# A change to a kernel

A Trainium2 kernel in raw Bass. Each change is traced through the code before it is run; then its result is given, and at the end why.

## The inputs

The reference program's inputs, by name, type and shape:

~~~text
x: float32 [4, 512, 128]
ctx_1024: float32 [4, 154, 128]
mask_BxS2_ff1: float32 [4, 154]
mask_Bx1xSxS2_ff0: float32 [4, 1, 512, 154]
L0_xattn_wq: float32 [128, 128]
L0_xattn_wk: float32 [128, 128]
L0_xattn_wv: float32 [128, 128]
L0_xattn_wo: float32 [128, 128]
L0_xattn_bo: float32 [128]
L0_xattn_ln_gamma: float32 [128]
L0_xattn_ln_beta: float32 [128]
L1_xattn_sa_wq: float32 [128, 128]
L1_xattn_sa_bq: float32 [128]
L1_xattn_sa_wk: float32 [128, 128]
L1_xattn_sa_bk: float32 [128]
L1_xattn_sa_wv: float32 [128, 128]
L1_xattn_sa_bv: float32 [128]
L1_xattn_sa_wo: float32 [128, 128]
L1_xattn_sa_bo: float32 [128]
L1_xattn_ca_wq: float32 [128, 128]
L1_xattn_ca_bq: float32 [128]
L1_xattn_ca_wk: float32 [128, 128]
L1_xattn_ca_bk: float32 [128]
L1_xattn_ca_wv: float32 [128, 128]
L1_xattn_ca_bv: float32 [128]
L1_xattn_ca_wo: float32 [128, 128]
L1_xattn_ca_bo: float32 [128]
L1_xattn_ln1_g: float32 [128]
L1_xattn_ln1_b: float32 [128]
L1_xattn_ln2_g: float32 [128]
L1_xattn_ln2_b: float32 [128]
L1_xattn_ln3_g: float32 [128]
L1_xattn_ln3_b: float32 [128]
L1_xattn_router_w: float32 [128, 8]
L1_xattn_router_b: float32 [8]
L1_xattn_e_w1: float32 [8, 128, 512]
L1_xattn_e_b1: float32 [8, 512]
L1_xattn_e_w2: float32 [8, 512, 128]
L1_xattn_e_b2: float32 [8, 128]
L2_xattn_ln1_g: float32 [128]
L2_xattn_ln1_b: float32 [128]
L2_xattn_ln2_g: float32 [128]
L2_xattn_ln2_b: float32 [128]
L2_xattn_ln3_g: float32 [128]
L2_xattn_ln3_b: float32 [128]
L2_xattn_a1_wq: float32 [128, 128]
L2_xattn_a1_wk: float32 [128, 128]
L2_xattn_a1_wv: float32 [128, 128]
L2_xattn_a1_wo: float32 [128, 128]
L2_xattn_a1_bo: float32 [128]
L2_xattn_a2_wq: float32 [128, 128]
L2_xattn_a2_wk: float32 [128, 128]
L2_xattn_a2_wv: float32 [128, 128]
L2_xattn_a2_wo: float32 [128, 128]
L2_xattn_a2_bo: float32 [128]
L2_xattn_ff_w1: float32 [128, 1024]
L2_xattn_ff_b1: float32 [1024]
L2_xattn_ff_w2: float32 [512, 128]
L2_xattn_ff_b2: float32 [128]
L2_xattn_d_q1: float32 [1]
L2_xattn_d_k1: float32 [1]
L2_xattn_d_v1: float32 [1]
L2_xattn_d_w1: float32 [1]
L2_xattn_d_q2: float32 [1]
L2_xattn_d_k2: float32 [1]
L2_xattn_d_v2: float32 [1]
L2_xattn_d_w2: float32 [1]
L3_xattn_ln1_w: float32 [128]
L3_xattn_ln2_w: float32 [128]
L3_xattn_Wq: float32 [128, 1024]
L3_xattn_Wk: float32 [128, 256]
L3_xattn_Wv: float32 [128, 256]
L3_xattn_Wo: float32 [1024, 128]
L3_xattn_Wgate: float32 [128, 512]
L3_xattn_Wup: float32 [128, 512]
L3_xattn_Wdown: float32 [512, 128]
~~~

## The kernel

This version passes the check below. Parts that the changes do not touch are left out, as marked.

~~~python
import concourse.bass as bass
import numpy as np
from concourse import mybir
from contextlib import ExitStack
B, TOKENS, CTX, D = 4, 512, 154, 128
P = 128
HEADS, HD = 16, 8
TILES = TOKENS // P
CTX_TAIL = CTX - P
GQ_HEADS, KV_HEADS, GQ_HD = 16, 4, 64
EXPERTS, FF = 8, 512
CH = FF // P
ROUND = 1.5 * 2.0 ** 23
HALF_ROUND = 1024.0
LOWEST = -1.0e30
STEPS = HEADS * 2
COLS = ["L1_xattn_sa_bq", "L1_xattn_sa_bk", "L1_xattn_ca_bq", "L1_xattn_ca_bk",
        "L0_xattn_ln_gamma", "L0_xattn_ln_beta", "L1_xattn_ln1_g", "L1_xattn_ln1_b", "L1_xattn_ln2_g",
        "L1_xattn_ln2_b", "L2_xattn_ln1_g", "L2_xattn_ln1_b", "L2_xattn_ln2_g", "L2_xattn_ln2_b",
        "L2_xattn_ln3_g", "L2_xattn_ln3_b", "L3_xattn_ln1_w", "L3_xattn_ln2_w"]
ROWS = ["L1_xattn_sa_bv", "L1_xattn_ca_bv", "L0_xattn_bo", "L1_xattn_sa_bo", "L1_xattn_ca_bo", "L2_xattn_a1_bo", "L2_xattn_a2_bo", "L2_xattn_ff_b2",
        "L0_xattn_ln_gamma", "L0_xattn_ln_beta", "L1_xattn_ln1_g", "L1_xattn_ln1_b", "L1_xattn_ln2_g",
        "L1_xattn_ln2_b", "L1_xattn_ln3_g", "L1_xattn_ln3_b"]
STEPS_SIZES = ["L2_xattn_d_q1", "L2_xattn_d_k1", "L2_xattn_d_v1", "L2_xattn_d_w1",
               "L2_xattn_d_q2", "L2_xattn_d_k2", "L2_xattn_d_v2", "L2_xattn_d_w2"]
class Attention:
    def __init__(self, index, name, cross, bias=False, masked=False, quant=0, causal=False, grouped=False):
        self.index, self.name, self.cross, self.bias, self.masked = index, name, cross, bias, masked
        self.quant, self.causal, self.grouped = quant, causal, grouped
        self.base = index * STEPS
        self.hT = (1, 2, 3, 5, 6, 8)[index]
        self.quant_base = (index - 3) * STEPS
        self.exact = index < 3
        self.lag = 3 if quant else 2
        if self.exact:
            self.steps = [(p, h) for h in range(HEADS) for p in range(2)]
        else:
            self.steps = [(p, h) for p in range(2) for h in range(HEADS)]
    def keys(self, p):
        return CTX if self.cross else (2 * P * (p + 1) if self.causal else TOKENS)
    def key_tiles(self, p):
        n = self.keys(p)
        return [(k, min(P, n - k * P)) for k in range((n + P - 1) // P)]
    def chunks(self, p):
        t, per = self.key_tiles(p), (4 if self.quant else 2)
        return [t[i:i + per] for i in range(0, len(t), per)]
    def units(self):
        out = []
        for g in range(GROUPS):
            if self.cross:
                out.append((g, None, [(1, 0, 0)]))
                out += [(g, h, [(0, 0, 0)]) for h in range(4 * g, 4 * g + 4)]
            else:
                for h in range(4 * g, 4 * g + 4):
                    out += [(g, h, [(0, 0, 0)]), (g, h, [(1, P, 0), (3, 3 * P, 3 * P)]), (g, h, [(2, 2 * P, 0)])]
        return out
GROUPS = HEADS // 4
Q_TERMS = [0, 0, 1, 0, 2, 1, 1, 2]
K_TERMS = [0, 1, 0, 2, 0, 1, 2, 1]
STACK = len(Q_TERMS) * HD
ATTNS = [Attention(0, "L0", cross=True, masked=True),
         Attention(1, "L1 self", cross=False, bias=True, causal=True),
         Attention(2, "L1 cross", cross=True, bias=True),
         Attention(3, "L2 self", cross=False, quant=1),
         Attention(4, "L2 cross", cross=True, quant=2),
         Attention(5, "L3", cross=True, masked=True, grouped=True)]
UNITS = {a.index: a.units() for a in ATTNS[:3]}
UNIT_BASE = {0: 0, 1: len(UNITS[0]), 2: len(UNITS[0]) + len(UNITS[1])}
ACT_STACKS = HEADS - 2
def columns(pieces):
    k, q, at = pieces[-1]
    return at + TOKENS - q
def count_chunks():
    number, copied, n, by = {}, [], 0, {"act": 0, "dve": 0}
    for a in ATTNS[3:]:
        for i, (p, _) in enumerate(a.steps):
            number[a.index, i] = list(range(n, n + len(a.chunks(p))))
            for _ in a.chunks(p):
                who = "act" if n % 2 and not a.quant else "dve"
                by[who] += 1
                copied.append((who, by[who]))
                n += 1
    return number, copied
CHUNK, COPIED = count_chunks()
POST_NORMS = ["L0_xattn_ln_gamma", "L1_xattn_ln1_g", "L1_xattn_ln2_g", "L1_xattn_ln3_g"]
POST_BIAS = ["L0_xattn_ln_beta", "L1_xattn_ln1_b", "L1_xattn_ln2_b", "L1_xattn_ln3_b"]
HT_SCALE = {2: "L0_xattn_ln_gamma", 3: "L1_xattn_ln1_g", 4: "L1_xattn_ln2_g", 5: "L2_xattn_ln1_g",
            6: "L2_xattn_ln2_g", 7: "L2_xattn_ln3_g", 8: "L3_xattn_ln1_w", 9: "L3_xattn_ln2_w"}
HT_BIAS = {2: "L0_xattn_ln_beta", 3: "L1_xattn_ln1_b", 4: "L1_xattn_ln2_b", 5: "L2_xattn_ln1_b",
           6: "L2_xattn_ln2_b", 7: "L2_xattn_ln3_b"}
SUM_BIAS = {1: "L0_xattn_bo", 2: "L1_xattn_sa_bo", 3: "L1_xattn_ca_bo", 5: "L2_xattn_a1_bo", 6: "L2_xattn_a2_bo",
            7: "L2_xattn_ff_b2"}
def build(nc, io, out):
    fp32, bf16, fp16, u32 = mybir.dt.float32, mybir.dt.bfloat16, mybir.dt.float16, mybir.dt.uint32
    ALU, ACT, AX = mybir.AluOpType, mybir.ActivationFunctionType, mybir.AxisListType
    ctx = ExitStack()
    with ctx:
        def sb(name, shape, dt=fp32):
            return ctx.enter_context(nc.sbuf_tensor(name, shape, dt))
        def sem(name):
            return ctx.enter_context(nc.semaphore(name))
        ident = sb("ident", [P, P])
        ident_half = sb("ident_half", [P, P], fp16)
        ident_bf = sb("ident_bf", [P, P], bf16)
        causalT = sb("causalT", [P, P], bf16)
        causal = sb("causal", [P, 2 * P], bf16)
# ... lines 107 to 154 left out
        mask_add = sb("mask_add", [P, TILES, CTX])
        k4_codes = sb("k4_codes", [P, 4, TOKENS], bf16)
        gq_qT = sb("gq_qT", [P, GQ_HEADS // 2, TOKENS])
        gq_o = sb("gq_o", [P, TILES, GQ_HEADS * GQ_HD])
# ... lines 159 to 171 left out
        top_rows = gq_v[:, :, :].rearrange("p a b -> p (a b)").bitcast(bf16).rearrange("p (a q) -> p a q", a=2)
        ones = sb("ones", [P, 4, P], bf16)
        ones_tail = sb("ones_tail", [P, 4, 32], bf16)
        v_wide = sb("v_wide", [P, TILES, 2, HEADS // 2 * (P + HD)])
# ... lines 176 to 189 left out
        turn = place.rearrange("p (a q) -> p a q", a=2)
        pT = k4_codes[:, :, :].rearrange("p a b -> p (a b)").bitcast(fp32).rearrange("p (a b q) -> p a b q", a=2, b=2)
        place = gq_o[:, 2:4, :].rearrange("p a b -> p (a b)").bitcast(bf16)
        pT_codes = place[:, 0:4 * TOKENS].rearrange("p (a b q) -> p a b q", a=2, b=TILES)
# ... lines 194 to 215 left out
        score = [ctx.enter_context(nc.psum_tensor(f"score{i}", [P, 2, 512], fp32)) for i in range(2)]
        trans = [ctx.enter_context(nc.psum_tensor(f"trans{i}", [P, 512], fp32)) for i in range(2)]
        acc = ctx.enter_context(nc.psum_tensor("acc", [P, 512], fp32))
        misc = ctx.enter_context(nc.psum_tensor("misc", [P, 512], fp32))
# ... lines 220 to 222 left out
        def one_bank(i, j):
            return score[i % 2][:, 0, j * CTX:(j + 1) * CTX]
# ... lines 225 to 308 left out
        def whole(t):
            return t[tuple(slice(None) for _ in t.shape)]
        def col(name):
            n = COLS.index(name)
            return cols[:, n:n + 1]
        def row_all(name):
            return rows[:, ROWS.index(name):ROWS.index(name) + 1, :].to_broadcast([P, TILES, D])
# ... lines 316 to 318 left out
        SEQUENCE_LOADS = 10
        def load_sequence(sp, one, arrived):
            col_dram = io["mask_BxS2_ff1"][one, :].rearrange("a k -> k a")
            for dst, src in [(x[:, :, :], x_dram[one, :, :, :].rearrange("a p t d -> p (a t) d")),
                             (ctx_in[:, 0, :], io["ctx_1024"][one, 0:P, :].rearrange("a p d -> p (a d)")),
                             (ctx_in[0:CTX_TAIL, 1, :], io["ctx_1024"][one, P:CTX, :].rearrange("a p d -> p (a d)")),
                             (pad_rep[:, :],
                              io["mask_BxS2_ff1"][one, :].rearrange("a k -> (a k)").partition_broadcast(P)),
                             (mask_add[:, :, :], mask_dram[one, :, :, :].rearrange("a p t k -> p (a t) k")),
                             (pad_col[:, 0:1], col_dram[0:P, :])] +\
                            [(pad_col[32 * j:32 * j + CTX_TAIL, 1:2], col_dram[P:CTX, :]) for j in range(4)]:
                sp.dma_start(dst, src).then_inc(arrived, 16)
        with nc.Block() as once:
# ... lines 332 to 337 left out
            for a, pre in enumerate(["L0_xattn_", "L1_xattn_sa_", "L1_xattn_ca_", "L2_xattn_a1_", "L2_xattn_a2_"]):
                for n, w in enumerate(["wq", "wk", "wv", "wo"]):
                    loads.append((attn_w[a][:, n, :], io[pre + w]))
            late_loads = [(e_b2, io["L1_xattn_e_b2"]), (e_w1, io["L1_xattn_e_w1"].rearrange("e d f -> d e f")),
                          (e_w2, io["L1_xattn_e_w2"].rearrange("e (c p) d -> p e c d", p=P)),
                          (ff_w1, io["L2_xattn_ff_w1"]),
                          (ff_w2, io["L2_xattn_ff_w2"].rearrange("(c p) d -> p c d", p=P)),
                          (gq_wv, io["L3_xattn_Wv"]), (gq_wo, io["L3_xattn_Wo"].rearrange("(c p) d -> p c d", p=P)),
                          (w_gate, io["L3_xattn_Wgate"]), (w_up, io["L3_xattn_Wup"]),
                          (w_down, io["L3_xattn_Wdown"].rearrange("(c p) d -> p c d", p=P))]
            late_weights = 16 * len(late_loads)
            @once.scalar
            def _(act):
                act.wait_ge(weights_in, 16 * len(loads))
                for dst, src in late_loads:
                    act.dma_start(whole(dst), src).then_inc(late_weights_in, 16)
            @once.sync
            def _(sp):
                for dst, src in loads:
                    sp.dma_start(dst if isinstance(dst, bass.AP) else whole(dst), src).then_inc(weights_in, 16)
                sp.wait_ge(ctx_in_cleared, 1)
                load_sequence(sp, bass.ds(0, 1), first_in)
                sp.wait_ge(first_in, SEQUENCE_LOADS * 16)
            @once.gpsimd
            def _(pool):
                nc.gpsimd.memset(ones[:, :, :], 0.0)
                nc.gpsimd.memset(ctx_in[:, :, :], 0.0)
                nc.gpsimd.memset(k4_codes[:, :, :], 0.0)
                nc.gpsimd.memset(pad_col[:, :], 1.0).then_inc(ctx_in_cleared, 1)
                nc.gpsimd.memset(gq_kT[:, :, :, :], 0.0)
                nc.gpsimd.memset(k_stack_ctx[:, :, :], 0.0)
                nc.gpsimd.memset(ctxT_tail4[:, :, :], 0.0)
                nc.gpsimd.memset(top_cols[:, :, :, :, :], 0.0)
                nc.gpsimd.memset(v_wide[:, :, :, :], 0.0).then_inc(cleared, 1)
                nc.gpsimd.memset(v_tail[:, :, :], 0.0).then_inc(cleared, 1)
                nc.gpsimd.memset(ones_tail[:, :, :], 0.0).then_inc(cleared, 1)
                pool.wait_ge(cleared, 3)
                wide = v_wide[:, :, :, :].rearrange("p t g (h c) -> p (t g) h c", c=P + HD)
                nc.gpsimd.memset(wide[:, :, :, P // 2:P // 2 + HD], 1.0)
            @once.vector
            def _(dve):
                for side, terms in (("q", Q_TERMS), ("k", K_TERMS)):
                    ins = nc.vector.memset(select[side][:, :, :], 0.0)
                ins.then_inc(select_cleared, 1)
                dve.wait_ge(weights_in, 16 * len(loads))
                dve.wait_ge(select_cleared, 1)
                dve.wait_ge(cleared, 3)
                for j in range(4):
                    nc.vector.memset(ones[32 * j:32 * j + 3, j, :], 1.0)
                    nc.vector.memset(ones_tail[32 * j:32 * j + 3, j, 0:CTX_TAIL], 1.0)
                for h in range(HEADS):
                    rows_h = slice(32 * (h % 4), 32 * (h % 4) + CTX_TAIL)
                    at = P // 2 + HD * (h % (HEADS // 2))
                    nc.vector.memset(v_tail[rows_h, h // 4, at:at + HD], 1.0)
                which = logits[:, :, :].rearrange("p a b -> p (a b)")
                nc.vector.tensor_reduce(which, ident[:, :].rearrange("p (c w) -> p w c", w=32), axis=AX.X, op=ALU.add)\
                    .then_inc(select_cleared, 1)
                dve.wait_ge(select_cleared, 2)
                for side, terms in (("q", Q_TERMS), ("k", K_TERMS)):
                    for n, part in enumerate(terms):
                        for two in range(2):
                            r = slice(32 * part, 32 * part + 32)
                            dst = select[side][r, two, :].rearrange("p (s n d) -> p s n d", s=2, d=HD)[:, :, n, :]
                            nc.vector.tensor_copy(
                                dst, which[r, 16 * two:16 * two + 16].rearrange("p (s d) -> p s d", d=HD))
                nc.vector.tensor_copy(ident_half[:, :], ident[:, :])
                nc.vector.tensor_copy(ident_bf[:, :], ident[:, :])
                nc.vector.tensor_copy(causal[:, :], causal_f[:, :])
                nc.vector.tensor_copy(causalT[:, :], causalT_f[:, :])
                nc.vector.memset(minus_half[:, :], -0.5).then_inc(out_written, 16)
                nc.vector.reciprocal(inv_sizes[:, :], sizes[:, :])
                for n, name in enumerate(["L1_xattn_sa_bq", "L1_xattn_ca_bq"]):
                    nc.vector.tensor_scalar(q_bias[:, n:n + 1], col(name), float(HD) ** -0.5, None, ALU.mult)
                for n in range(2):
                    q, k, vv, w = (sizes[:, 4 * n + i:4 * n + i + 1] for i in range(4))
                    nc.vector.tensor_scalar(exp_scale[:, n:n + 1], q, k, float(HD) ** -0.5, ALU.mult, ALU.mult)
                    nc.vector.tensor_scalar(out_scale[:, n:n + 1], vv, w, None, ALU.mult)
                half = GQ_HD // 2
                wq3 = gq_wq[:, :].rearrange("p (h d) -> p h d", d=GQ_HD)
                wqr = gq_wq_rot[:, :].rearrange("p (h d) -> p h d", d=GQ_HD)
                nc.vector.tensor_scalar(wqr[:, :, 0:half], wq3[:, :, half:], -1.0, None, ALU.mult)
                nc.vector.tensor_copy(wqr[:, :, half:], wq3[:, :, 0:half])
                wk3 = gq_wk_raw[:, :].rearrange("p (h d) -> p h d", d=GQ_HD)
                for twin in range(2):
                    nc.vector.tensor_copy(gq_wk[:, :, twin, :], wk3)
                    nc.vector.tensor_scalar(gq_wk_rot[:, :, twin, 0:half], wk3[:, :, half:], -1.0, None, ALU.mult)
                    nc.vector.tensor_copy(gq_wk_rot[:, :, twin, half:], wk3[:, :, 0:half])
        def copy_chunk(copy, s, c, tiles):
            full = [k for k, m in tiles if m == P]
            if full:
                ins = copy(pT[:, s % 2, full[0]:full[-1] + 1, :],
                           trans[c % 2][:, 0:2 * P * len(full)].rearrange("p (k q) -> p k q", q=2 * P))
            if len(full) < len(tiles):
                at = 2 * P * len(full)
                ins = copy(pT[0:CTX_TAIL, s % 2, tiles[-1][0], :], trans[c % 2][0:CTX_TAIL, at:at + 2 * P])
            return ins
        with nc.Fori(0, B) as b:
          with nc.Block() as block:
            @block.sync
            def _(sp):
                for a in ATTNS[:3]:
                    for n, side in enumerate("kq"):
                        sp.wait_ge(parts_ready, 2 * a.index + n + 1)
                        m = CTX if side == "k" and a.cross else TOKENS
                        for g in range(2, GROUPS):
                            for part in range(3):
                                sp.dma_start(fours[side][32 * part:32 * part + 32, g, 0:m],
                                             parts[side][32 * g:32 * g + 32, part, 0:m]).then_inc(four_moved[g], 16)
                sp.wait_ge(normed_ready, 9)
                sp.wait_ge(resid_ready, 8)
                load_sequence(sp, bass.ds((b + 1) % B, 1), next_in)
                sp.wait_ge(summed, 5)
                sp.dma_start(out_dram[bass.ds(b, 1), :, :, :].rearrange("a p t d -> p (a t) d"), y[:, :, :])\
                    .then_inc(out_written, 16)
                sp.wait_ge(next_in, SEQUENCE_LOADS * 16)
            @block.tensor
            def _(pe):
                def raise_tiles(src):
                    for t in range(TILES):
                        ins = nc.tensor.transpose(misc[:, t * P:(t + 1) * P], src[:, t, :], ident[:, :])
                    return ins
                def keep_clock(n):
                    for _ in range(n):
                        nc.tensor.matmul(trans[1][:, :], ident_bf[:, :], k4_codes[:, 0, :], start=True, stop=True)
                def raise_context(src, bank):
                    nc.tensor.transpose(bank[:, 0:P], src[:, 0, :], ident[:, :])
                    return nc.tensor.transpose(bank[:, P:CTX], src[0:CTX_TAIL, 1, :], ident[0:CTX_TAIL, 0:CTX_TAIL])
                def raise_normed(n):
                    pe.wait_ge(normed_ready, n)
                    raise_tiles(normed).then_inc(normedT_raised, 1)
                def project(a):
                    w = attn_w[a.index]
                    kv, n = (ctxT, CTX) if a.cross else (hT, TOKENS)
                    pe.wait_ge(hT_ready, a.hT)
                    def queries():
                        nc.tensor.matmul(misc[:, :], w[:, 0, :], hT[:, :], start=True, stop=True).then_inc(q_raised, 1)
                    if a.quant:
                        queries()
                    nc.tensor.matmul((trans[0] if a.exact else acc)[:, 0:n], w[:, 1, :], kv[:, 0:n], start=True, stop=True)\
                        .then_inc(k_raised, 1)
                    if a.exact:
                        queries()
                    if a.exact and a.cross:
                        nc.tensor.matmul(acc[:, 0:D], kv[:, 0:P], w[:, 2, :], start=True, stop=True)
                        ins = nc.tensor.matmul(acc[:, D:2 * D], ctxT_tail4[:, :, :].rearrange("p a k -> p (a k)"),
                                               w[:, 2, :], start=True, stop=True)
                    else:
                        bank = acc if a.exact else score[1][:, 1, :]
                        for k, m in a.key_tiles(1):
                            ins = nc.tensor.matmul(bank[0:m, k * D:(k + 1) * D], kv[:, k * P:k * P + m], w[:, 2, :],
                                                   start=True, stop=True)
                    ins.then_inc(v_raised, 1)
                    if a.exact:
                        keep_clock(0)
                def stack(a, n):
                    side, c, m = "kq"[n % 2], n // 2, CTX if n % 2 == 0 and a.cross else TOKENS
                    if n in (0, 4):
                        pe.wait_ge(four_ready, 2 * a.index + n // 4 + 1)
                    if n in (8, 12):
                        pe.wait_ge(four_moved[n // 4], 6 * 16 * (a.index + 1))
                    if n >= 6:
                        pe.wait_ge(stacked["act"], ACT_STACKS * a.index + n - 3)
                    bank = up_bank[n] if n < 4 else trans[n % 2]
                    nc.tensor.matmul(bank[:, 0:m], select[side][0:96, c % 2, :], fours[side][0:96, c // 2, 0:m],
                                     start=True, stop=True).then_inc(select_raised, 1)
                def scores(a, i):
                    p, h = a.steps[i]
                    n = a.keys(p)
                    if a.exact and i == 0:
                        pe.wait_ge(stacked["dve"], 2 * (a.index + 1))
                    if a.exact and i % 8 == 0:
                        pe.wait_ge(stacked["act"], ACT_STACKS * a.index + 2 + i // 2)
                    if i >= 2:
                        pe.wait_ge(top_ready if a.masked or a.exact else probs_ready, (a.base if a.masked or a.exact else a.quant_base) + i - 1)
                    for j in range(2):
                        t = 2 * p + j
                        dst = one_bank(i, j) if a.grouped else score[i % 2][:, j, 0:n]
                        if a.grouped:
                            q, k = gq_qT[:, h // 2, :], gq_kT[:, h % 2, h // (GQ_HEADS // KV_HEADS), :]
                        elif a.exact:
                            r = STACK * (h % 2)
                            q, k = q_stack[r:r + STACK, h // 2, :], (k_stack_ctx if a.cross else k_stack)[r:r + STACK, h // 2, :]
                        else:
                            r = 32 * (h // 4)
                            q, k = qT_codes[r:r + 32, :], k4_codes[r:r + 32, h % 4, :]
                        ins = nc.tensor.matmul(dst, q[:, t * P:(t + 1) * P], k[:, 0:n], start=True, stop=not a.causal)
                        if a.causal:
                            hidden = 2 * P if j == 0 else P
                            ins = nc.tensor.matmul(score[i % 2][:, j, n - hidden:n], ident_bf[:, :],
                                                   causal[:, 0:hidden], start=False, stop=True)
                    ins.then_inc(scores_ready, 1)
                def raise_tops(a, g):
                    pe.wait_ge(top_split, GROUPS * a.index + g + 1)
                    if g:
                        pe.wait_ge(top_rows_ready, GROUPS * a.index + g)
                    for t in range(TILES):
                        ins = nc.tensor.transpose(misc[:, :].bitcast(bf16)[:, t * P:(t + 1) * P],
                                                  top_cols[:, g % 2, t, :, :].rearrange("p j c -> p (j c)"),
                                                  ident_bf[:, :])
                    ins.then_inc(top_raised, 1)
                def scores_transposed(a, u):
# ... lines 539 to 544 left out
                    if u == 0 or UNITS[a.index][u - 1][0] != g:
                        pe.wait_ge(top_rows_ready, GROUPS * a.index + g + 1)
                    bank = trans[u % 2]
                    for k, q0, c0 in pieces:
                        n = TOKENS - q0
                        for j in (range(4) if head is None else [head % 4]):
# ... lines 551 to 555 left out
                            else:
                                dst = bank[:, c0:c0 + n]
                                keys = (k_stack_ctx if a.cross else k_stack)[r:r + STACK, h // 2, k * P:(k + 1) * P]
                                one = ones[:, j, :]
                            nc.tensor.matmul(dst, keys, q_stack[r:r + STACK, h // 2, q0:TOKENS], start=True, stop=False)
                            if a.causal:
                                nc.tensor.matmul(bank[:, c0:c0 + P], ident_bf[:, :], causalT[:, :],
                                                 start=False, stop=False)
                            ins = nc.tensor.matmul(dst, one, top_rows[:, g % 2, q0:TOKENS],
                                                   start=False, stop=True)
                    ins.then_inc(scoresT_ready, 1)
                def weigh_transposed(a, u):
# ... lines 568 to 608 left out
                def transposes(a, i):
# ... lines 610 to 614 left out
                    for c, tiles in zip(CHUNK[a.index, i], a.chunks(p)):
# ... lines 616 to 618 left out
                        for slot, (k, m) in enumerate(tiles):
                            for j in range(2):
                                at = slice((2 * slot + j) * P, (2 * slot + j + 1) * P)
                                if a.quant:
                                    ins = nc.tensor.transpose(trans[c % 2][:, :].bitcast(fp16)[0:m, at],
                                                              codes[:, i % 2, j, k * P:k * P + m], ident_half[:, :])
                                else:
                                    ins = nc.tensor.transpose(trans[c % 2][0:m, at],
                                                              probs[:, i % 2, j, k * P:k * P + m], ident[:, :])
                        ins.then_inc(chunk_raised, 1)
# ... lines 629 to 648 left out
                def grouped_out(s):
                    k = s // 2
                    pe.wait_ge(o_step_ready, s + 1)
                    if k:
                        pe.wait_ge(oT_ready, 2 + k)
                    p, c = k // 8, k % 8
                    for j in range(2):
                        ins = nc.tensor.transpose(out_bank[:, j * P:(j + 1) * P],
                                                  gq_o[:, 2 * p + j, c * P:(c + 1) * P], ident[:, :])
                    ins.then_inc(oT_raised, 1)
                    if k:
                        grouped_wo(k - 1)
                def grouped_wo(k):
                    p, c = k // 8, k % 8
                    pe.wait_ge(oT_ready, 2 + k + 1)
                    for j in range(2):
                        ins = nc.tensor.matmul(wo_bank[:, (2 * p + j) * D:(2 * p + j + 1) * D],
                                               gq_oT[:, c, (2 * p + j) * P:(2 * p + j + 1) * P], gq_wo[:, c, :],
                                               start=(k == 0 and j == 0), stop=(k == GQ_HEADS - 1 and j == 1))
                    if k == GQ_HEADS - 1:
                        ins.then_inc(wo_ready, 1)
                def attend(a):
                    if a.grouped:
                        pe.wait_ge(gq_q_ready, GQ_HEADS // 2)
                    else:
                        pe.wait_ge(q_ready, a.index - 2)
                    pe.wait_ge(k_ready, a.index - 2)
                    pe.wait_ge(v_ready, a.index - 2)
                    for i in range(STEPS + a.lag + (4 if a.grouped else 1)):
                        if i < STEPS:
                            scores(a, i)
                        if 0 <= i - a.lag < STEPS:
                            transposes(a, i - a.lag)
                        if a.lag < i <= STEPS + a.lag:
                            weigh(a, i - a.lag - 1)
                        if a.grouped and i >= a.lag + 4 and (i - a.lag) % 2:
                            grouped_out(i - a.lag - 4)
                def project_out(a):
                    if a.exact:
                        keep_clock(0)
                    else:
                        pe.wait_ge(o_ready, a.index - 2)
                        raise_tiles(o).then_inc(oT_raised, 1)
                        pe.wait_ge(oT_ready, a.index - 2)
                    for t in range(TILES):
                        if a.exact:
                            pe.wait_ge(halves_ready, 5 * a.index + 2 + t)
                        ins = nc.tensor.matmul(acc_t[:, t, :], oT[:, t * P:(t + 1) * P], attn_w[a.index][:, 3, :],
                                               start=True, stop=True)
                    ins.then_inc(wo_ready, 1)
                    keep_clock(0)
                def ups(w, c, bank):
                    return nc.tensor.matmul(bank, w[:, c * P:(c + 1) * P], hT[:, :], start=True, stop=True)
                def downs(bank, h, w):
                    for t in range(TILES):
                        for c in range(CH):
                            ins = nc.tensor.matmul(bank[:, t * D:(t + 1) * D], h[:, c, t * P:(t + 1) * P], w[:, c, :],
                                                   start=(c == 0), stop=(c == CH - 1))
                    return ins
                def experts():
                    pe.wait_ge(late_weights_in, late_weights)
                    pe.wait_ge(hT_ready, 4)
                    for t in range(TILES):
                        ins = nc.tensor.matmul(misc[:, t * EXPERTS:(t + 1) * EXPERTS], hT[:, t * P:(t + 1) * P],
                                               router_w[:, :], start=True, stop=True)
                    ins.then_inc(logits_raised, 1)
                    def up(e):
                        for c in range(CH):
                            n = e * CH + c
                            if n >= 4:
                                pe.wait_ge(up_done, n - 3)
                            ups(e_w1[:, e, :], c, up_bank[n % 4]).then_inc(up_raised, 1)
                    def down(e):
                        pe.wait_ge(up_done, (e + 1) * CH)
                        if e >= 2:
                            pe.wait_ge(down_added, e - 1)
                        downs(trans[e % 2], ff_h[:, e % 2, :, :], e_w2[:, e, :, :]).then_inc(down_raised, 1)
                    up(0)
                    for e in range(EXPERTS):
# ... lines 728 to 735 left out
                        if e == 3:
                            pe.wait_ge(combineT_ready, 1)
                            for t in range(TILES):
                                ins = nc.tensor.matmul(acc_t[:, t, :], combineT[:, t * P:(t + 1) * P], e_b2[:, :],
                                                       start=True, stop=True)
                            ins.then_inc(b2_raised, 1)
                        if e == 5:
# ... lines 743 to 745 left out
                def feed_forward(n, w_g, w_u, w_d):
                    for c in range(CH):
                        if c >= 2:
                            pe.wait_ge(gate_ready, n * CH + c - 1)
                        ups(w_g, c, score[0][:, c % 2, :]).then_inc(gate_raised, 1)
                        if c >= 2:
                            pe.wait_ge(ff_h_ready, n * CH + c - 1)
                        ups(w_u, c, score[1][:, c % 2, :]).then_inc(ff_up_raised, 1)
                    pe.wait_ge(ff_h_ready, (n + 1) * CH)
                    downs(trans[0], ff_h[:, 0, :, :], w_d).then_inc(ff_down_raised, 1)
                def grouped_project():
                    pe.wait_ge(hT_ready, 8)
                    pe.wait_ge(ctx_nT_ready, 1)
                    for g in range(KV_HEADS):
                        at = slice((g % 2) * CTX, (g % 2 + 1) * CTX)
                        wk = gq_wk[:, g, :, :].rearrange("p a d -> p (a d)")
                        wr = gq_wk_rot[:, g, :, :].rearrange("p a d -> p (a d)")
                        nc.tensor.matmul((acc if g // 2 else misc)[:, at], wk, ctx_nT[:, :], start=True, stop=True)
                        ins = nc.tensor.matmul(trans[g // 2][:, at], wr, ctx_nT[:, :], start=True, stop=True)
                    ins.then_inc(k_raised, 1)
                    for k, m in ((0, P), (1, CTX_TAIL)):
                        ins = nc.tensor.matmul(score[1][0:m, 1, k * KV_HEADS * GQ_HD:(k + 1) * KV_HEADS * GQ_HD],
                                               ctx_nT[:, k * P:k * P + m], gq_wv[:, :], start=True, stop=True)
                    ins.then_inc(v_raised, 1)
                    for c in range(GQ_HEADS // 2):
# ... lines 771 to 774 left out
                        at = slice(c * P, (c + 1) * P)
                        nc.tensor.matmul(score[0][:, c % 2, :], gq_wq[:, at], hT[:, :], start=True, stop=True)
                        nc.tensor.matmul(score[1][:, c % 2, :], gq_wq_rot[:, at], hT[:, :], start=True, stop=True)\
                            .then_inc(gq_q_raised, 1)
                raise_context(ctx_in, trans[0]).then_inc(ctxT_raised, 1)
                raise_tiles(x).then_inc(normedT_raised, 1)
                pe.wait_ge(ctxT_ready, 1)
# ... lines 782 to 803 left out
            def _(act):
                def features(n):
                    act.wait_ge(normedT_raised, n)
                    if n == 1:
                        ins = nc.scalar.copy(hT[:, :], misc[:, :])
                    elif n in HT_BIAS:
                        ins = nc.scalar.activation(hT[:, :], misc[:, :], ACT.Identity, bias=col(HT_BIAS[n]),
                                                   scale=col(HT_SCALE[n]))
                    else:
                        ins = nc.scalar.activation(hT[:, :], misc[:, :], ACT.Copy, scale=col(HT_SCALE[n]))
                    ins.then_inc(hT_ready, 1)
                def cast_queries(a):
                    act.wait_ge(q_raised, a.index + 1)
                    for dst in (qT, parts["q"][:, 0, :]):
                        if a.bias:
                            ins = nc.scalar.activation(dst, misc[:, :], ACT.Identity, scale=float(HD) ** -0.5,
                                                       bias=q_bias[:, a.index - 1:a.index])
                        else:
                            ins = nc.scalar.activation(dst, misc[:, :], ACT.Copy, scale=float(HD) ** -0.5)
                    ins.then_inc(q_cast, 1)
                def copy_stacks(a):
                    m = CTX if a.cross else TOKENS
                    for n in range(HEADS):
                        if n in (1, 3):
                            continue
                        act.wait_ge(select_raised, a.index * HEADS + n + 1)
                        bank = up_bank[n] if n < 4 else trans[n % 2]
                        if n % 2:
                            ins = nc.scalar.copy(q_stack[:, n // 2, :], bank[:, :])
                        else:
                            ins = nc.scalar.copy((k_stack_ctx if a.cross else k_stack)[:, n // 2, 0:m], bank[:, 0:m])
                        ins.then_inc(stacked["act"], 1)
                def attend_exact(a):
                    units = UNITS[a.index]
                    half = len(units) // 2
                    def copy_acc(n):
                        act.wait_ge(weighed, UNIT_BASE[a.index] + half * (n + 1))
                        if n:
                            act.wait_ge(halves_ready, 5 * a.index + 1)
                        nc.scalar.copy(acc_sb[:, :], acc[:, :]).then_inc(acc_copied, 1)
                    def copy_tops(g):
                        act.wait_ge(top_raised, GROUPS * a.index + g + 1)
                        nc.scalar.copy(top_rows[:, g % 2, :], misc[:, :].bitcast(bf16)[:, 0:TOKENS])\
                            .then_inc(top_rows_ready, 1)
                    copy_tops(0)
                    for u, (g, head, pieces) in enumerate(units):
# ... lines 850 to 855 left out
                        bias = pad_col_add[:, (head is None):(head is None) + 1] if a.index == 0 else 0.0
                        nc.scalar.activation(expT[:, u % 3, 0:n], trans[u % 2][:, 0:n], ACT.Exp, bias=bias)\
                            .then_inc(expT_ready, 1)
                        if g + 1 < GROUPS and u + 2 < len(units) and units[u + 2][0] != g and units[u + 1][0] == g:
# ... lines 860 to 915 left out
                def gates(n, func):
                    for c in range(CH):
                        act.wait_ge(gate_raised, n * CH + c + 1)
                        if c >= 2:
                            act.wait_ge(ff_h_ready, n * CH + c - 1)
                        bias = ffb_cols[:, CH + c:CH + c + 1] if n == 0 else 0.0
                        nc.scalar.activation(ff_g[:, c % 2, :], score[0][:, c % 2, :], func, bias=bias)\
                            .then_inc(gate_ready, 1)
                def outputs(a):
                    act.wait_ge(oT_raised, a.index - 2)
                    nc.scalar.copy(oT[:, :], misc[:, :]).then_inc(oT_ready, 1)
                act.wait_ge(ctxT_raised, 1)
                nc.scalar.copy(ctxT_tail4[:, :, 0:CTX_TAIL],
                               trans[0][:, P:CTX].unsqueeze(1).to_broadcast([P, 4, CTX_TAIL]))
                nc.scalar.copy(ctxT[:, :], trans[0][:, 0:CTX]).then_inc(ctxT_ready, 1)
                features(1)
                for a in ATTNS[:3]:
# ... lines 933 to 951 left out
            def _(dve):
                order = [0]
                def then(ins):
                    order[0] += 1
                    ins.then_inc(dve_order, 1)
                    dve.wait_ge(dve_order, order[0])
# ... lines 958 to 981 left out
                def spread_values(a, dst, src, at):
                    if a.bias:
                        r = slice(dst.start_partition(), dst.start_partition() + dst.shape[0])
                        bv = rows[r, ROWS.index(("L1_xattn_sa_bv", "L1_xattn_ca_bv")[a.index - 1]), at:at + src.free_size()]
                        if len(src.shape) == 3:
                            bv = bv.rearrange("p (h d) -> p h d", d=HD)
                        ins = nc.vector.tensor_tensor(dst, src, bv, ALU.add)
                    else:
                        ins = nc.vector.tensor_copy(dst, src)
                    ins.then_inc(v_spread, 1)
                def project(a):
                    n = CTX if a.cross else TOKENS
                    if a.quant:
                        dve.wait_ge(q_raised, a.index + 1)
                        s = 4 * (a.quant - 1)
                        def rounded(dst, src, size, m=P):
                            then(nc.vector.tensor_scalar(dst, src, inv_sizes[0:m, s + size:s + size + 1], ROUND,
                                                         ALU.mult, ALU.add))
                            then(nc.vector.tensor_scalar(dst, dst, ROUND - 128.0, ROUND + 127.0, ALU.max, ALU.min))
# ... lines 1001 to 1004 left out
                        for j in range(4):
                            ins = nc.vector.tensor_scalar(k4_codes[:, j, 0:n], kf[:, 0:n], -ROUND,
                                                          head_mask[:, j:j + 1], ALU.add, ALU.mult)
                        ins.then_inc(k_ready, 1)
# ... lines 1009 to 1015 left out
                    def split(side, n):
                        src, p3 = {"q": qT, "k": kf}[side], parts[side]
                        then(nc.vector.tensor_tensor(src[:, 0:n], src[:, 0:n], p3[:, 0, 0:n], ALU.subtract))
                        then(nc.vector.tensor_copy(p3[:, 1, 0:n], src[:, 0:n]))
                        nc.vector.tensor_tensor(p3[:, 2, 0:n], src[:, 0:n], p3[:, 1, 0:n], ALU.subtract)\
                            .then_inc(parts_ready, 1)
                    dve.wait_ge(k_raised, a.index + 1)
                    if a.index == 0:
                        nc.vector.tensor_scalar(pad_add[:, :], pad_rep[:, :], -1.0, 1.0e10, ALU.add, ALU.mult)
                        nc.vector.tensor_scalar(pad_col_add[:, :], pad_col[:, :], -1.0, 1.0e10, ALU.add, ALU.mult)
                        for dst in (kf[:, 0:n], parts["k"][:, 0, 0:n]):
                            ins = nc.vector.tensor_tensor(dst, trans[0][:, 0:n], pad_rep[:, :], ALU.mult)
                    else:
                        bias = col(("L1_xattn_sa_bk", "L1_xattn_ca_bk")[a.index - 1])
                        for dst in (kf[:, 0:n], parts["k"][:, 0, 0:n]):
                            ins = nc.vector.tensor_scalar(dst, trans[0][:, 0:n], bias, None, ALU.add)
                    then(ins)
                    split("k", n)
# ... lines 1034 to 1058 left out
                def split_tops(a, g):
                    tops = minus_top[:, :].rearrange("p (t h) -> p t h", h=HEADS)[:, :, 4 * g:4 * g + 4]
                    to = top_cols[:, g % 2, :, :, :]
                    dve.wait_ge(top_ready, a.base + 8 * (g + 1))
                    if g >= 2:
                        dve.wait_ge(top_raised, GROUPS * a.index + g - 1)
                    then(nc.vector.tensor_copy(to[:, :, :, 0], tops))
                    then(nc.vector.tensor_tensor(top_left[:, :, :], tops, to[:, :, :, 0], ALU.subtract))
                    then(nc.vector.tensor_copy(to[:, :, :, 1], top_left[:, :, :]))
                    nc.vector.tensor_tensor(to[:, :, :, 2], top_left[:, :, :], to[:, :, :, 1], ALU.subtract)\
                        .then_inc(top_split, 1)
                def divide_sums(a, n, piece, of):
                    at = slice(piece * TOKENS // of, (piece + 1) * TOKENS // of)
                    dve.wait_ge(acc_copied, 2 * a.index + n + 1)
                    then(nc.vector.reciprocal(inv_sum[:, at], acc_sb[P // 2:P, at]))
                    ins = nc.vector.tensor_tensor(oT[n * P // 2:(n + 1) * P // 2, at], acc_sb[0:P // 2, at],
                                                  inv_sum[:, at], ALU.mult)
                    if n or piece == of - 1:
                        ins.then_inc(halves_ready, 1)
                def attend_exact(a):
                    for g in range(GROUPS):
                        for i in range(8):
                            top(a, 8 * g + i)
                            if g == 3 and i % 2:
                                divide_sums(a, 0, i // 2, 4)
                        split_tops(a, g)
                        if g == 0:
                            values(a)
                    for t in range(TILES):
                        divide_sums(a, 1, t, TILES)
                def top(a, i):
# ... lines 1090 to 1107 left out
                    elif a.quant:
                        nc.vector.tensor_reduce(raw, score[i % 2][:, :, 0:n], axis=AX.X, op=ALU.max, negate=True)\
                            .then_inc(top_found, 1)
                        return
                    else:
                        ins = nc.vector.tensor_reduce(dst, score[i % 2][:, :, 0:n], axis=AX.X, op=ALU.max, negate=True)
                    ins.then_inc(top_ready, 1)
                def invert(a, i):
                    p, h = a.steps[i]
                    two = slice(2 * p, 2 * p + 2)
                    t, v_ = (z[:, :].rearrange("p (t h) -> p t h", h=HEADS)[:, two, h] for z in (total, inv_total))
                    dve.wait_ge(probs_ready, a.quant_base + i + 1)
                    if a.cross:
                        then(nc.vector.tensor_scalar(t, t, sizes[:, 7:8], None, ALU.mult))
                    nc.vector.reciprocal(v_, t).then_inc(inv_ready, 1)
                def grouped_step(a, i):
                    p, h = a.steps[i]
                    two = slice(2 * p, 2 * p + 2)
                    dve.wait_ge(pv_ready, a.quant_base + i + 1)
                    t, v_ = (z[:, :].rearrange("p (t h) -> p t h", h=HEADS)[:, two, h] for z in (total, inv_total))
                    then(nc.vector.reciprocal(v_, t))
                    bank = (misc if i % 2 else acc)[:, 0:2 * GQ_HD].rearrange("p (j d) -> p j d", j=2)
                    for j in range(2):
                        at = (2 * p + j) * HEADS + h
                        ins = nc.vector.tensor_scalar(gq_o[:, 2 * p + j, h * GQ_HD:(h + 1) * GQ_HD], bank[:, j, :],
                                                      inv_total[:, at:at + 1], None, ALU.mult)
                    ins.then_inc(o_step_ready, 1)
# ... lines 1135 to 1161 left out
                def copy_codes(s, c, tiles):
                    bank = trans[c % 2][:, :].bitcast(fp16)
                    full = [k for k, m in tiles if m == P]
                    ins = nc.vector.tensor_scalar(pT_codes[:, s % 2, full[0]:full[-1] + 1, :],
                                                  bank[:, 0:2 * P * len(full)].rearrange("p (k q) -> p k q", q=2 * P),
                                                  -HALF_ROUND, 255.0, ALU.add, ALU.min)
                    if len(full) < len(tiles):
                        at = 2 * P * len(full)
                        ins = nc.vector.tensor_scalar(pT_codes[0:CTX_TAIL, s % 2, tiles[-1][0], :],
                                                      bank[0:CTX_TAIL, at:at + 2 * P], -HALF_ROUND, 255.0,
                                                      ALU.add, ALU.min)
                    return ins
                def add_up(n, src):
                    dve.wait_ge(resid_ready, n)
                    if n == 1:
                        dve.wait_ge(out_written, (b + 1) * 16)
                    dst = x if 4 <= n <= 7 else y
                    return nc.vector.tensor_tensor(dst[:, :, :], src, resid[:, :, :], ALU.add)
                def sublayer(a):
                    project(a)
                    (attend_exact if a.exact else attend)(a)
                    dve.wait_ge(wo_ready, a.index + 1)
# ... lines 1184 to 1233 left out
                for e in range(EXPERTS):
# ... lines 1235 to 1237 left out
                    for t in range(TILES):
                        ins = nc.vector.scalar_tensor_tensor(
                            out=y[:, t, :], in0=trans[e % 2][:, t * D:(t + 1) * D], scalar=combine[:, t, e:e + 1],
                            in1=(y if e else x)[:, t, :], op0=ALU.mult, op1=ALU.add)
                    ins.then_inc(down_added, 1)
# ... lines 1243 to 1253 left out
                def feed_forward(n):
# ... lines 1255 to 1265 left out
                    dve.wait_ge(ff_down_raised, n + 1)
                down_t = trans[0][:, :].rearrange("p (t d) -> p t d", t=TILES)
                feed_forward(0)
                add_up(6, down_t).then_inc(summed, 1)
# ... lines 1270 to 1272 left out
                for g in range(KV_HEADS // 2):
                    two = [z[:, 0:2 * CTX].rearrange("p (g k) -> p g k", g=2)
                           for z in (acc if g else misc, trans[g])]
                    dst, tmp = turn[:, :, 0:CTX], turn[:, :, CTX:2 * CTX]
                    cs, sn = (rope_q[:, n:n + 1, 0:CTX].to_broadcast([P, 2, CTX]) for n in range(2))
# ... lines 1278 to 1301 left out
                add_up(8, down_t).then_inc(summed, 1)
            @block.gpsimd
            def _(pool):
                order = [0]
                def then(ins):
                    order[0] += 1
                    ins.then_inc(pool_order, 1)
                    pool.wait_ge(pool_order, order[0])
                def flat(z):
                    return z[:, :, :]
                def deviations(n):
                    pool.wait_ge(stats_ready, n)
                    nc.gpsimd.tensor_tensor(rstd[:, :], spread[:, :], minus_half[:, :], ALU.pow).then_inc(rstd_ready, 1)
                def post_norm(n):
                    pool.wait_ge(normed_ready, n)
                    then(nc.gpsimd.tensor_tensor(x[:, :, :], normed[:, :, :], row_all(POST_NORMS[n - 1]), ALU.mult))
                    nc.gpsimd.tensor_tensor(x[:, :, :], x[:, :, :], row_all(POST_BIAS[n - 1]), ALU.add)\
                        .then_inc(x_ready, 1)
                    pool.wait_ge(x_ready, n)
                def residual(bias):
                    if bias is None:
                        ins = nc.gpsimd.tensor_copy(resid[:, :, :], x[:, :, :])
                    else:
                        ins = nc.gpsimd.tensor_tensor(resid[:, :, :], x[:, :, :], row_all(bias), ALU.add)
                    ins.then_inc(resid_ready, 1)
                def quantise(a):
                    def heads(z, i):
                        p, h = a.steps[i]
                        return z[:, :].rearrange("p (t h) -> p t h", h=HEADS)[:, 2 * p:2 * p + 2, h]
                    def scale_top(i):
                        pool.wait_ge(top_found, a.quant_base + i + 1)
                        nc.gpsimd.tensor_scalar(heads(minus_top, i), heads(top_score, i),
                                                exp_scale[:, a.quant - 1:a.quant], None, ALU.mult).then_inc(top_ready, 1)
# ... lines 1335 to 1360 left out
                pool.wait_ge(ctx_stats, 1)
                nc.gpsimd.tensor_tensor(rstd[:, 0:2], spread[:, 0:2], minus_half[:, 0:2], ALU.pow).then_inc(ctx_rstd, 1)
                deviations(4)
                post_norm(4)
# ... lines 1365 to 1388 left out
            def _(sp):
                sp.wait_ge(out_written, 16 * (B + 1))
def constants():
# ... lines 1392 to 1397 left out
    c["expert_no"] = np.tile(np.arange(EXPERTS, dtype=np.float32), (P, 1))
    inv_freq = (np.float32(1.0) / np.float32(10000.0) ** (np.arange(0, GQ_HD, 2, dtype=np.float32) / np.float32(GQ_HD)))
    angle = (np.arange(TOKENS, dtype=np.float32)[:, None] * inv_freq[None, :].astype(np.float32)).astype(np.float64)
    angle = np.tile(angle, (1, P // (GQ_HD // 2))).T
# ... lines 1402 to 1404 left out
def kernel(**inputs):
# ... lines 1406 to 1417 left out
    io = {n: nc.dram_tensor("in_" + n, z.shape, mybir.dt.from_np(z.dtype), kind="ExternalInput").ap() for n, z in arrays.items()}
    out = nc.dram_tensor("out", (B, TOKENS, D), mybir.dt.float32, kind="ExternalOutput").ap()
# ... lines 1420 to 1422 left out
~~~

## The check

Each version is built for the chip and then run in the instruction-level simulator with its race detector on. The run must end, and the outputs must be finite and agree with the reference within bounds. A version can fail by a data race, a semaphore race, a deadlock, NaN or inf, wrong values, a read of memory that it has not written, or a refusal by the build. The simulator fills memory that was never written with NaN and refuses most reads of bytes that still belong to an earlier tile.

## Change 1, to the kernel above

~~~diff
--- before.py
+++ after.py
@@ -362,7 +362,6 @@
             def _(pool):
                 nc.gpsimd.memset(ones[:, :, :], 0.0)
                 nc.gpsimd.memset(ctx_in[:, :, :], 0.0)
-                nc.gpsimd.memset(k4_codes[:, :, :], 0.0)
                 nc.gpsimd.memset(pad_col[:, :], 1.0).then_inc(ctx_in_cleared, 1)
                 nc.gpsimd.memset(gq_kT[:, :, :, :], 0.0)
                 nc.gpsimd.memset(k_stack_ctx[:, :, :], 0.0)
@@ -458,7 +457,8 @@
                     return ins
                 def keep_clock(n):
                     for _ in range(n):
-                        nc.tensor.matmul(trans[1][:, :], ident_bf[:, :], k4_codes[:, 0, :], start=True, stop=True)
+                        nc.tensor.matmul(trans[1][:, :], ident_bf[:, :],
+                                         ones[:, :, :].rearrange("p j c -> p (j c)"), start=True, stop=True)
                 def raise_context(src, bank):
                     nc.tensor.transpose(bank[:, 0:P], src[:, 0, :], ident[:, :])
                     return nc.tensor.transpose(bank[:, P:CTX], src[0:CTX_TAIL, 1, :], ident[0:CTX_TAIL, 0:CTX_TAIL])
@@ -488,7 +488,7 @@
                                                    start=True, stop=True)
                     ins.then_inc(v_raised, 1)
                     if a.exact:
-                        keep_clock(0)
+                        keep_clock(8)
                 def stack(a, n):
                     side, c, m = "kq"[n % 2], n // 2, CTX if n % 2 == 0 and a.cross else TOKENS
                     if n in (0, 4):
@@ -685,7 +685,7 @@
                             grouped_out(i - a.lag - 4)
                 def project_out(a):
                     if a.exact:
-                        keep_clock(0)
+                        keep_clock(8)
                     else:
                         pe.wait_ge(o_ready, a.index - 2)
                         raise_tiles(o).then_inc(oT_raised, 1)
@@ -696,7 +696,7 @@
                         ins = nc.tensor.matmul(acc_t[:, t, :], oT[:, t * P:(t + 1) * P], attn_w[a.index][:, 3, :],
                                                start=True, stop=True)
                     ins.then_inc(wo_ready, 1)
-                    keep_clock(0)
+                    keep_clock(8)
                 def ups(w, c, bank):
                     return nc.tensor.matmul(bank, w[:, c * P:(c + 1) * P], hT[:, :], start=True, stop=True)
                 def downs(bank, h, w):
~~~

### Trace

1. Inventory.
   - Hunk 1 removes the Pool memset of `k4_codes` (bf16 [128, 4, 512]) in the `once` block.
   - Hunk 2 changes the moving operand of `keep_clock` from `k4_codes[:, 0, :]` to `ones` (bf16 [128, 4, 128]) flattened. The output stays all of `trans[1]`.
   - Hunk 3 makes `project(a)` for exact attentions issue 8 of these matmuls after `v_raised`.
   - Hunk 4 puts 8 at the head of `project_out` for exact attentions.
   - Hunk 5 puts 8 after `wo_ready` in every `project_out`.
   - No semaphore is added or moved.

2. Does any wait go with the removed memset? It carried no `then_inc`. `ctx_in_cleared` still rises on the `pad_col` memset, and `cleared` still reaches 3 from `v_wide`, `v_tail` and `ones_tail`. The counts are unchanged.

3. Who writes `k4_codes` before its first read?
   - Printed `scores` reads `k4_codes[r:r + 32, h % 4, 0:n]` for attentions 3 and 4, after `k_ready`. The L2 self project writes `k4_codes[:, j, 0:n]` for j = 0..3 with n = 512, so all 128 partitions and all 4 × 512 elements.
   - L2 cross rewrites 0:154 and reads 0:154.
   - The alias `pT` (2 × 2 × 256 fp32 = 4096 bytes, the same 4096 bytes) is used by L3. Its tail copy writes only rows 0:26 of key tile 1, but by then L2 self has filled every byte. Even a 128-row read would find written memory.
   - Another alias in the omitted allocation lines cannot be checked. Among printed reads, the full-width L2 self write closes the question.

4. Is the new operand legal and written?
   - `ones` is contiguous, so "p j c -> p (j c)" gives [128, 512] bf16, matching bf16 `ident_bf`. K = 128 and N = 512 fp32 outputs fill one 2 KiB bank, the Trainium skill's limit for one matmul.
   - Pool clears all of `ones`. DVE waits `cleared` 3 and then sets rows 32j..32j+2. Both happen in `once`, before the loop's block.
   - `scores_transposed` already reads `ones[:, j, :]` on the same engine, and no printed line in the loop writes it. The operand is a constant, unlike `k4_codes`, which DVE rewrites in L2.

5. Hunk 3, a = 0: can another engine be reading `trans[1]`?
   - K goes to `trans[0]`, Q to `misc`, V to `acc`. DVE reads `trans[0]`, ACT reads `misc`, `values` takes V. The eight fillers touch only `trans[1]`, another bank.
   - The initial `raise_context(ctx_in, trans[0])` also avoids it.
   - For a = 1 and 2, `pe.wait_ge(hT_ready, a.hT)` (2, 3) sits behind the previous sublayer's normalisation, after its softmax.
   - Next on the bank is `stack` n = 5, then 7..15. TensorE matmuls complete in program order, so the filler lands first; ACT reads only after `select_raised`. Nothing overlaps.

6. Hunk 4: might ACT still be in `ACT.Exp` on `trans[1]`?
   - L0 has 4 × 5 = 20 units and L1 has 16 × 3 = 48, so the last units, 19 and 47, use `trans[1]`. L2 units are also 20.
   - ACT reads the bank and then increments `expT_ready`. Weighing unit 19 needs `expT`, so PE must have waited for that count; the wait itself is in left-out lines of `weigh_transposed`.
   - `copy_acc(1)` waits `weighed` for all units and reads `acc`, not `trans[1]`. The following `halves_ready` waits remain where they were. With all weighing issued before `project_out`, the last Exp is over.

7. Hunk 5, after `wo_ready`:
   - DVE then reads `acc_t`. Is `acc_t` in `trans[1]`? The experts put `e_b2` sums in `acc_t` while `downs` use `trans[e % 2]`, which would be incompatible with that aliasing. `raise_normed` writes `misc`.
   - For a = 2 the experts follow; `downs(trans[1])` at e = 1 starts its own groups with `start=(c == 0)`.
   - For a = 3, the last `trans[1]` chunk was copied to `pT_codes` before it was weighed. L2 cross then writes the bank from PE again.
   - For a = 4, `feed_forward` uses `trans[0]`, and `grouped_project` overwrites `trans[1]` later.

8. Could `start=True` clear bits of an open group? The zero region is the one bank written. At all three sites no accumulation in `trans[1]` is open: the score groups there ended with `stop=True`, and the weighing sums live in `acc`. The accumulated values survive.

9. Could a left-out context transpose for L3 sit in `trans[1]` with a reader pending across a filler? `raise_context` takes a bank argument and its second call is not printed. No printed line shows this, so it stays residual risk.

10. Across batches, `keep_clock` in the next L0 project comes after the L3 chunks and grouped projection have been consumed through `hT_ready` and the output chain. `ones` is unchanged at b = 1 and b = 3.

11. Weighing: no fault follows from printed lines. The riskiest access is the filler at the head of `project_out` over a bank ACT has just exponentiated, closed by the weighing's dependence on `expT_ready`. The removed clear is covered by the full `k4_codes[:, j, 0:n]` write. The forecast is a pass, with some doubt from hidden aliases.

Verdict before the run: it passes the check (chance of passing: 86 in 100).

### Result

The version passed the check.

## Why change 1 passed

A near version produced NaN or inf:

~~~text
NonfiniteError: k4_codes has 126 nan elements, 0.1922607421875%
~~~

From that version to this one:

~~~diff
--- before.py
+++ after.py
@@ -363,5 +363,4 @@
                 nc.gpsimd.memset(ones[:, :, :], 0.0)
                 nc.gpsimd.memset(ctx_in[:, :, :], 0.0)
-                nc.gpsimd.memset(k4_codes[:, :, :], 0.0)
                 nc.gpsimd.memset(pad_col[:, :], 1.0).then_inc(ctx_in_cleared, 1)
                 nc.gpsimd.memset(gq_kT[:, :, :, :], 0.0)
@@ -459,5 +458,6 @@
                 def keep_clock(n):
                     for _ in range(n):
-                        nc.tensor.matmul(trans[1][:, :], ident_bf[:, :], k4_codes[:, 0, :], start=True, stop=True)
+                        nc.tensor.matmul(trans[1][:, :], ident_bf[:, :],
+                                         ones[:, :, :].rearrange("p j c -> p (j c)"), start=True, stop=True)
                 def raise_context(src, bank):
                     nc.tensor.transpose(bank[:, 0:P], src[:, 0, :], ident[:, :])
@@ -489,5 +489,5 @@
                     ins.then_inc(v_raised, 1)
                     if a.exact:
-                        keep_clock(16)
+                        keep_clock(8)
                 def stack(a, n):
                     side, c, m = "kq"[n % 2], n // 2, CTX if n % 2 == 0 and a.cross else TOKENS
@@ -686,5 +686,5 @@
                 def project_out(a):
                     if a.exact:
-                        keep_clock(16)
+                        keep_clock(8)
                     else:
                         pe.wait_ge(o_ready, a.index - 2)
@@ -697,5 +697,5 @@
                                                start=True, stop=True)
                     ins.then_inc(wo_ready, 1)
-                    keep_clock(16)
+                    keep_clock(8)
                 def ups(w, c, bank):
                     return nc.tensor.matmul(bank, w[:, c * P:(c + 1) * P], hT[:, :], start=True, stop=True)
~~~

The delicate place is the operand of `keep_clock`. In this kernel `k4_codes` is also `pT`, the same bytes viewed as fp32. `copy_chunk` fills it with L3's fp32 probabilities, and the removed memset ran only in `once`. From b = 1, the exact attentions would read those bytes through `k4_codes[:, 0, :]` as bf16. The low half of an fp32 word is arbitrary, so some halves have a NaN bit pattern.

The near version fits this. The view has 128 × 512 = 65536 elements, and 126 of them are 0.1922607421875%. It holds 32768 low halves, and an all-ones 8-bit exponent is expected in about 1 of 256, or 128. The message names the tensor but not the batch, so b = 1 in L0's `project` is the likely first site.

The line that prevents it is `ones[:, :, :].rearrange("p j c -> p (j c)")`. Only zeros and ones are written there, in `once`, and no printed loop line writes it. With that reader gone, the memset has no printed reader left: L2 self rewrites all 4 × 512 codes before its scores.

The deciding rule, that a matmul operand holding NaN is refused, comes from the message. In the starting kernel `keep_clock(0)` issued no such read. Whether the near version's NaN would matter on a chip was not run; printed writers of `trans[1]` start afresh.

The trace in hindsight. The forecast was right. Step 4 decided it: `ones` is written in `once` and stays constant, and step 10 carries that to b = 1 and b = 3. The trace did not see what the new operand avoids. Step 3 named the alias `pT` but asked only whether bytes were written, not what fp32 bytes mean when read as bf16. One label in step 6 is false: it gives 20 units to "L2", but `UNITS` covers only `ATTNS[:3]`, and the third attention there is L1 cross (index 2). Its count of 20 is right, so the argument stands. Step 6 rested on a wait in left-out `weigh_transposed`, step 5 on an unprinted `up_bank`, and step 9 on an unprinted `raise_context` call. The pass settles these doubts about `trans[1]` for the simulator only.

To carry over. When a filler or warm-up instruction reads a buffer that has an alias of another dtype, check what bit patterns the last writer leaves there on the second loop trip, not only that the bytes were written.
